# Expert phase: PSUM placement and waits for the gate and down matmul outputs

A Trainium2 kernel in raw Bass, reviewed for correctness before it was run.

## The reference

~~~python
import numpy as np
import jax
import jax.numpy as jnp
def _softmax(x, axis=-1):
    return jax.nn.softmax(x, axis=axis)
def _gelu(x):
    return jax.nn.gelu(x, approximate=True)
def _silu(x):
    return jax.nn.silu(x)
def _sigmoid(x):
    return jax.nn.sigmoid(x)
def _layernorm(x, axis=-1, eps=1e-05):
    m = jnp.mean(x, axis=axis, keepdims=True)
    v = jnp.var(x, axis=axis, keepdims=True)
    return (x - m) / jnp.sqrt(v + eps)
def _scatter_add(tgt, idx, src, axis=0):
    return tgt.at[idx].add(src)
def _segment_sum(src, seg, n):
    return jax.ops.segment_sum(src, seg, n)
kernel_name = 'mk_adaln_d1_jaxref_r8_812131'
def setup_inputs(seed: int=0):
    np.random.seed(seed)
    _w = jnp.asarray
    def _L0_attn_setup():
        import jax, jax.numpy as jnp
        import numpy as np
        DIM = 128
        HEADS = 16
        HEAD_DIM = DIM // HEADS
        def apply_rope(x):
            B, S, H, D = x.shape
            half = D // 2
            freqs = 1.0 / 10000.0 ** (jnp.arange(half, dtype=jnp.float32) / half)
            pos = jnp.arange(S, dtype=jnp.float32)
            angles = pos[:, None] * freqs[None, :]
            sin = jnp.sin(angles)[None, :, None, :]
            cos = jnp.cos(angles)[None, :, None, :]
            x1, x2 = (x[..., :half], x[..., half:])
            return jnp.concatenate([x1 * cos - x2 * sin, x1 * sin + x2 * cos], axis=-1)
        key = jax.random.key(seed)
        ks = jax.random.split(key, 5)
        x = jax.random.normal(ks[0], (2, 256, DIM), dtype=jnp.float32)
        s = 1.0 / np.sqrt(DIM)
        qkv_w = jax.random.uniform(ks[1], (3 * DIM, DIM), minval=-s, maxval=s, dtype=jnp.float32)
        qkv_b = jax.random.uniform(ks[2], (3 * DIM,), minval=-s, maxval=s, dtype=jnp.float32)
        proj_w = jax.random.uniform(ks[3], (DIM, DIM), minval=-s, maxval=s, dtype=jnp.float32)
        proj_b = jax.random.uniform(ks[4], (DIM,), minval=-s, maxval=s, dtype=jnp.float32)
        return {'x': x, 'qkv_w': qkv_w, 'qkv_b': qkv_b, 'proj_w': proj_w, 'proj_b': proj_b}
    _L0_attn_in = _L0_attn_setup()
    def _L0_ffn_setup():
        import jax, jax.numpy as jnp
        import numpy as np
        NUM_EXPERTS = 160
        TOP_K = 8
        ROUTED_SCALE = 2.5
        HIDDEN = 128
        INTER = 64
        key = jax.random.key(seed)
        ks = jax.random.split(key, 7)
        B, S = (1, 256)
        return {'hidden_states': jax.random.normal(ks[0], (B, S, HIDDEN), dtype=jnp.float32), 'router_w': jax.random.normal(ks[1], (NUM_EXPERTS, HIDDEN), dtype=jnp.float32) * 0.02, 'expert_bias': jnp.zeros((NUM_EXPERTS,), dtype=jnp.float32), 'w_gate': jax.random.normal(ks[2], (NUM_EXPERTS, INTER, HIDDEN), dtype=jnp.float32) * 0.02, 'w_down': jax.random.normal(ks[3], (NUM_EXPERTS, HIDDEN, INTER), dtype=jnp.float32) * 0.02, 'w_gate_shared': jax.random.normal(ks[4], (INTER, HIDDEN), dtype=jnp.float32) * 0.02, 'w_down_shared': jax.random.normal(ks[5], (HIDDEN, INTER), dtype=jnp.float32) * 0.02}
    _L0_ffn_in = _L0_ffn_setup()
    _L0_c = _w((lambda *s: np.random.randn(*s).astype(np.float32) * 0.05)(16, 128))
    _L0_wmod = _w((lambda *s: np.random.randn(*s).astype(np.float32) * 0.05)(128, 6 * 128) * 128 ** (-0.5))
    _d = {'L0_attn_x': _L0_attn_in['x'], 'L0_attn_qkv_w': _L0_attn_in['qkv_w'], 'L0_attn_qkv_b': _L0_attn_in['qkv_b'], 'L0_attn_proj_w': _L0_attn_in['proj_w'], 'L0_attn_proj_b': _L0_attn_in['proj_b'], 'L0_ffn_router_w': _L0_ffn_in['router_w'], 'L0_ffn_expert_bias': _L0_ffn_in['expert_bias'], 'L0_ffn_w_gate': _L0_ffn_in['w_gate'], 'L0_ffn_w_down': _L0_ffn_in['w_down'], 'L0_ffn_w_gate_shared': _L0_ffn_in['w_gate_shared'], 'L0_ffn_w_down_shared': _L0_ffn_in['w_down_shared'], 'L0_c': _L0_c, 'L0_wmod': _L0_wmod}
    _x0 = _d['L0_attn_x']
    _d['L0_attn_x'] = jax.random.normal(jax.random.fold_in(jax.random.key(seed), 1), (16, 512, 128), dtype=_x0.dtype)
    del _x0
    return _d
def reference(L0_attn_x, L0_attn_qkv_w, L0_attn_qkv_b, L0_attn_proj_w, L0_attn_proj_b, L0_ffn_router_w, L0_ffn_expert_bias, L0_ffn_w_gate, L0_ffn_w_down, L0_ffn_w_gate_shared, L0_ffn_w_down_shared, L0_c, L0_wmod):
    def _L0_attn_ref(x, qkv_w, qkv_b, proj_w, proj_b):
        import jax, jax.numpy as jnp
        import numpy as np
        DIM = 128
        HEADS = 16
        HEAD_DIM = DIM // HEADS
        def apply_rope(x):
            B, S, H, D = x.shape
            half = D // 2
            freqs = 1.0 / 10000.0 ** (jnp.arange(half, dtype=jnp.float32) / half)
            pos = jnp.arange(S, dtype=jnp.float32)
            angles = pos[:, None] * freqs[None, :]
            sin = jnp.sin(angles)[None, :, None, :]
            cos = jnp.cos(angles)[None, :, None, :]
            x1, x2 = (x[..., :half], x[..., half:])
            return jnp.concatenate([x1 * cos - x2 * sin, x1 * sin + x2 * cos], axis=-1)
        B, S, D = x.shape
        qkv = x @ qkv_w.T + qkv_b
        q, k, v = jnp.split(qkv, 3, axis=-1)
        q = q.reshape(B, S, HEADS, HEAD_DIM)
        k = k.reshape(B, S, HEADS, HEAD_DIM)
        v = v.reshape(B, S, HEADS, HEAD_DIM)
        q = apply_rope(q)
        k = apply_rope(k)
        scale = 1.0 / np.sqrt(HEAD_DIM)
        attn = jnp.einsum('bqhd,bkhd->bhqk', q, k) * scale
        mask = jnp.triu(jnp.ones((S, S), dtype=bool), k=1)
        attn = jnp.where(mask[None, None], -1000000000.0, attn)
        attn = jax.nn.softmax(attn, axis=-1)
        out = jnp.einsum('bhqk,bkhd->bqhd', attn, v).reshape(B, S, D)
        return out @ proj_w.T + proj_b
    def _L0_ffn_ref(hidden_states, router_w, expert_bias, w_gate, w_down, w_gate_shared, w_down_shared):
        import jax, jax.numpy as jnp
        import numpy as np
        NUM_EXPERTS = 160
        TOP_K = 8
        ROUTED_SCALE = 2.5
        HIDDEN = 128
        INTER = 64
        B, S, H = hidden_states.shape
        x = hidden_states.reshape(-1, H)
        T = x.shape[0]
        logits = x @ router_w.T + expert_bias[None, :]
        probs = jax.nn.sigmoid(logits)
        top_w, top_idx = jax.lax.top_k(probs, TOP_K)
        top_w = top_w / (jnp.sum(top_w, axis=-1, keepdims=True) + 1e-09)
        top_w = top_w * ROUTED_SCALE
        combine = jnp.zeros((T, NUM_EXPERTS), dtype=x.dtype)
        combine = combine.at[jnp.arange(T)[:, None], top_idx].set(top_w)
        h1 = jax.nn.silu(jnp.einsum('th,eih->eti', x, w_gate))
        h1w = h1 * combine.T[:, :, None]
        routed = jnp.einsum('eti,ehi->th', h1w, w_down)
        shared = jax.nn.silu(x @ w_gate_shared.T) @ w_down_shared.T
        return (routed + shared).reshape(B, S, H)
    x = L0_attn_x
    mod = (_silu(L0_c) @ L0_wmod).reshape(L0_c.shape[0], 6, 1, -1)
    sa, ca, ga, sb, cb, gb = (mod[:, 0], mod[:, 1], mod[:, 2], mod[:, 3], mod[:, 4], mod[:, 5])
    ga = (2 * (ga >= 0) - 1) * jnp.maximum(jnp.abs(ga), 0.25)
    gb = (2 * (gb >= 0) - 1) * jnp.maximum(jnp.abs(gb), 0.25)
    h = _layernorm(x, axis=-1) * (1 + ca) + sa
    x = x + ga * _L0_attn_ref(h, L0_attn_qkv_w, L0_attn_qkv_b, L0_attn_proj_w, L0_attn_proj_b)
    h = _layernorm(x, axis=-1) * (1 + cb) + sb
    x = x + gb * _L0_ffn_ref(h, L0_ffn_router_w, L0_ffn_expert_bias, L0_ffn_w_gate, L0_ffn_w_down, L0_ffn_w_gate_shared, L0_ffn_w_down_shared)
    return x
_drawn_inputs = setup_inputs
def setup_inputs(seed=0):
    import zlib
    import numpy as np
    out = dict(_drawn_inputs(seed))
    spreads = {'L0_ffn_expert_bias': (0.0, 0.8)}
    factors = {'L0_attn_qkv_w': 5.559,
     'L0_attn_qkv_b': 6.662,
     'L0_attn_proj_w': 4.401,
     'L0_attn_proj_b': 4.331,
     'L0_ffn_router_w': 8.0,
     'L0_ffn_w_gate': 8.0,
     'L0_ffn_w_down': 8.0,
     'L0_ffn_w_gate_shared': 8.0,
     'L0_ffn_w_down_shared': 8.0,
     'L0_c': 3.022,
     'L0_wmod': 2.897}
    for name, (base, spread) in spreads.items():
        noise = np.random.default_rng([zlib.crc32(name.encode()), seed]).standard_normal(out[name].shape)
        drawn = base * np.exp(spread * noise) if base else spread * noise
        out[name] = jnp.asarray(drawn.astype(out[name].dtype))
    for name, factor in factors.items():
        out[name] = (out[name] * factor).astype(out[name].dtype)
    return out
~~~

## The kernel before

This version passed the check below.

Parts that the change does not touch are left out, as marked.

~~~python
from contextlib import ExitStack
import concourse.bass as bass
import concourse.mybir as mybir
from concourse.alu_op_type import AluOpType as ALU
F32, BF16, I32, U32 = mybir.dt.float32, mybir.dt.bfloat16, mybir.dt.int32, mybir.dt.uint32
ACT = mybir.ActivationFunctionType
AX = mybir.AxisListType
P = 128
NB, S, D = 16, 512, 128
NT = S // P
H, HD = 16, 8
NE, TOPK, INTER = 160, 8, 64
GRP = 4
PAGED = 14
FULL = NB - PAGED
SPAN = S * TOPK // P
NPAGE = NE + PAGED * SPAN
NGRP = NPAGE // GRP
PCOL = -(-PAGED * SPAN // P)
PAIRS = NE // 2
WIDE = 32
NWIDE = NE // WIDE
SLOTS = 8
MAXROW = 48
Q_RUNS = ((0, (0, 0, 0)), (3, (1, 1)), (5, (2,)))
K_RUNS = ((0, (0, 1, 2)), (3, (0, 1)), (5, (0,)))
EPS = 1e-5
SCALE = 1.0 / HD ** 0.5
NEG = -3.0e38
WROW = INTER + D
PACK = GRP * INTER + GRP * D // 2
TAKEN = float(2 ** 18)
TILES = 7
DEEP = 8
AHEAD = 4
SWITCH = 50
LEFT = 20
# ... lines 38 to 65 left out
def build(nc, x, wts, brow, wexp, wpack, wds, const, constb, restb, constd, out):
    with ExitStack() as ctx:
        def sb(name, shape, dt=F32):
            return ctx.enter_context(nc.sbuf_tensor(name, shape, dt))
        def sem(name):
            return ctx.enter_context(nc.semaphore(name))
        qd = nc.dram_tensor("q_stacks", (NB, 2, 64, 8 * S), BF16, kind="Internal").ap()
        kd = nc.dram_tensor("k_stacks", (NB, 2, 64, 8 * S), BF16, kind="Internal").ap()
        pages = nc.dram_tensor("pages", (NPAGE * P, D), F32, kind="Internal").ap()
        results = nc.dram_tensor("results", (NPAGE * P, D), F32, kind="Internal").ap()
        eb_d = nc.dram_tensor("eb_parts", (1, 3 * NE), BF16, kind="Internal").ap()
        ends_d = nc.dram_tensor("page_ends", (1, PAGED * NE), F32, kind="Internal").ap()
        table_d = nc.dram_tensor("page_table", (PCOL * P,), I32, kind="Internal").ap()
# ... lines 79 to 174 left out
        bank = [ctx.enter_context(nc.psum_tensor(f"bank{i}", [P, 512], F32)) for i in range(8)]
        MX, ST, PV, MA, MB = bank[0:2], bank[2:5], bank[5], bank[6], bank[7]
# ... lines 177 to 208 left out
        SETDONE = 7
# ... lines 210 to 289 left out
        MODDONE = 11
# ... lines 291 to 300 left out
        ZG = 4
        ZN = SPAN // GRP // ZG
# ... lines 303 to 305 left out
        def clear(e, z):
            dst = pages[bass.ds(z * (ZG * GRP * P), ZG * GRP * P), :].rearrange("(b p r) c -> p b (r c)", b=ZG, p=P)
            src = free_rows[:, :, :].rearrange("p (o r) c -> p o (r c)", o=1).broadcast_to([P, ZG, GRP * D])
            e.dma_start(dst, src).then_inc(s_zfill, 16)
        def first_clears():
            return [{"sp": lambda e, z=z: [e.wait_ge(s_set, SETDONE - 1), clear(e, z)]} for z in range(Z0)]
        def clears(n):
            return [{"sp": lambda e, z=z: clear(e, z)} for z in range(zeros(n - 1), zeros(n))]
        def pre(n):
# ... lines 315 to 361 left out
            for w, prev in (("q", None), ("k", "q")):
# ... lines 363 to 401 left out
                def store(e, w=w):
                    pre_g.wait(e, w + "_3", n)
                    stacks = (qd if w == "q" else kd)[bass.ds(n, 1)].rearrange("o a r (g t) -> (o a) r g t", t=S)
                    for first, parts in (Q_RUNS if w == "q" else K_RUNS):
                        m = len(parts)
                        for par in range(2):
                            dst = stacks[par, first * 8:(first + m) * 8].rearrange("(s r) g t -> (r g) s t", s=m)
                            src = part[w][par * 64:(par + 1) * 64, parts[0]:parts[0] + (1 if w == "q" else m), :]
                            e.dma_start(dst, src.broadcast_to([64, m, S]) if w == "q" and m > 1 else src) \
                             .then_inc(s_store[w], 16)
                steps.append({"pe": proj_a, "dve": rope_a})
# ... lines 413 to 429 left out
        UNITS = 10
# ... lines 431 to 434 left out
        MAX_PIECES = (((3, 0),), ((2, 0), (0, 3 * P)), ((1, 0), (1, 2 * P)))
        EXP_PIECES = (((0, 0),), ((1, 0), (3, 3 * P)), ((2, 0), (2, 2 * P)))
# ... lines 437 to 446 left out
        def max_unit(n, g):
            c, u = divmod(g, UNITS)
            par = 1 - u % 2
            rows_ = slice(64 * par, 64 * par + 64)
            pieces = unit_half(u, MAX_PIECES)
            def begin(e):
# ... lines 453 to 477 left out
            def reduce(e):
                e.wait_ge(s_mxp, n * 4 * UNITS + g + 1)
                if g == 0:
                    fin_d.wait(e, "i0", n - 1)
                at = (u % 4 // 2 * 16 + par * 8 + 2 * c + u // 4) if u < 8 else 32 + 4 * par + c
                e.tensor_reduce(block_max[:, at, :], MX[g % 2][:, :].rearrange("p (k t) -> p k t", t=P),
                                AX.X, ALU.max).then_inc(s_mxd, 1)
            return begin, step, len(pieces) + 2, reduce
        def max_end(n):
# ... lines 487 to 518 left out
            def store(e):
                wait(e, s_fina, n + 1)
                for par in range(2):
                    dst = qd[bass.ds(n, 1), par].rearrange("o r t -> (o r) t")[MAXROW:MAXROW + 3, :]
                    e.dma_start(dst.rearrange("r (g t) -> g r t", t=P),
                                rmax_T[32 * par:32 * par + 32, :].rearrange("g (r t) -> g r t", t=P)) \
                     .then_inc(s_mstore, 16)
            return split, turn, keep, store
        def stack(d, n, c):
            return d[bass.ds(n, 1)].rearrange("o a r t -> (o a r) t")[:, 2 * c * S:(2 * c + 2) * S]
        def exp_place(h, par, j):
            if j == 2:
                return 8 + par, 2 * P * h
            return (0 if j == 0 else 4) + 2 * h + par, 3 * P if j == 3 else 0
        def exp_loads(n, quads):
            def load(e, c):
# ... lines 535 to 539 left out
        def exp_unit(n, g):
            c, u = divmod(g, UNITS)
            par = u % 2
            rows_ = slice(64 * par, 64 * par + 64)
            pieces = unit_half(u, EXP_PIECES)
            prev = 3 if g >= 3 else g + 4 * UNITS - max(k for k in range(4 * UNITS) if k % 3 == g % 3)
# ... lines 546 to 569 left out
            def expo(e):
                e.wait_ge(s_exp, n * 4 * UNITS + g + 1)
                if u == 0:
                    wait(e, s_pv, 4 * n + c - 1)
                slot = (c % 2) * UNITS + exp_place(pieces[0][0], par, pieces[0][1])[0]
                e.activation(prob[:, slot, :], ST[g % 3][:, :], ACT.Exp, scale=SCALE).then_inc(s_exa, 1)
            return begin, step, len(pieces) + 2, expo
# ... lines 577 to 632 left out
        LAG = 0
# ... lines 634 to 701 left out
        def to_logits(n):
            steps = []
            P_, A_, D_, G_ = (post_p, post_a, post_d, post_g) if n < PAGED else (full_p, full_a, full_d, full_g)
# ... lines 705 to 788 left out
        def picks(n):
            P_, A_, D_, G_ = (post_p, post_a, post_d, post_g) if n < PAGED else (full_p, full_a, full_d, full_g)
# ... lines 791 to 825 left out
        def post(n):
            steps = to_logits(n)
            P_, A_, D_, G_ = post_p, post_a, post_d, post_g
# ... lines 829 to 1070 left out
        SH_UP, SH_DOWN = bank[5], [bank[6], bank[5]]
        def shared():
            up_steps, down_steps = [], []
            for m in range(NB // 2):
# ... lines 1075 to 1086 left out
                def act(e, m=m, b=b):
                    e.wait_ge(s_shu, m + 1)
                    wait(e, s_shd, m - 1)
                    e.activation(hs[b][:, :], SH_UP[:, :], ACT.Silu).then_inc(s_sha, 1)
                def scale(e, m=m, b=b):
                    if m == 0:
# ... lines 1093 to 1118 left out
        PRE_AT = (0.021, 0.061, 0.15, 0.207, 0.274, 0.36, 0.422, 0.474, 0.481, 0.553, 0.611, 0.636, 0.688, 0.751)
        PRE_LATE = (0.017, 0.031, 0.035, 0.035, 0.033, 0.069, 0.03, 0.035, 0.042, 0.023, 0.035, 0.027, 0.027, 0.049)
        FIRST_AT = (0.535, 0.548, 0.573, 0.646, 0.668, 0.721, 0.723, 0.729, 0.776, 0.796, 0.85, 0.851, 0.859, 0.909,
                    0.91, 0.939, 0.964)
        FIRST_LATE = (0.005, 0.016, 0.021, 0.009, 0.025, 0.025, 0.004, 0.024, 0.016, 0.026, 0.002, 0.027, 0.018,
                      0.042, 0.008, 0.016, 0.017)
        SECOND_AT = (0.018, 0.059, 0.101, 0.175, 0.175, 0.175, 0.19, 0.236, 0.261, 0.265, 0.305, 0.405, 0.444, 0.49)
        SECOND_LATE = (0.018, 0.008, 0.054, 0.018, 0.001, 0.023, 0.024, 0.014, 0.03, 0.031, 0.033, 0.027, 0.018,
                       0.031)
        def turn_a(i):
            streams = []
            if i >= -1:
                streams.append((core(i), 0.0, 0.98, 0.95))
            if 0 <= i < NB:
                _, end_turn, end_keep, end_store = max_end(i)
                streams.append(([{"pe": end_turn, "act": end_keep, "sp": end_store}], 0.015, 0.015))
                streams.append((exp_loads(i, (0,)), 0.03, 0.03))
                streams.append((exp_loads(i, (1,)), 0.28, 0.28))
                streams.append((exp_loads(i, (2,)), 0.53, 0.53))
                streams.append((exp_loads(i, (3,)), 0.78, 0.78))
            if i <= 0:
                streams.append((first_clears()[(0, 1, 5)[i + 2]:(1, 5, Z0)[i + 2]], (0.6, 0.45, 0.2)[i + 2], 0.9))
                if i > -2:
                    streams.append((x_loads(2, 4) if i == -1 else x_loads(4, 9) + x_loads(9, NB), 0.1, 0.6))
            elif i < PAGED:
                streams.append((clears(i), 0.3, 0.7))
            if -2 < i < NB - 2:
                streams.append(([{"sp": lambda e: plain_rows(e, i + 2)}], 0.05, 0.05))
            if i == -2:
                streams.append((pre(0)[3:], 0.0, 0.52, 0.6))
                streams.append((max_loads(0, (0, 1)), 0.54, 0.56))
                streams.append((pre(1)[:AHEAD1], 0.57, 1.0, 0.6))
            elif i == -1:
                streams.append((pre(1)[AHEAD1:], 0.0, 0.28, 0.6))
                streams.append((max_loads(1, (0,)), 0.86, 0.86))
                streams.append((max_loads(1, (1,)), 0.98, 0.98))
            elif i < NB - 2:
                streams.append((pre(i + 2), PRE_AT, PRE_LATE))
                streams.append((max_loads(i + 2, (0, 1)), 0.87, 0.92))
            if i == NB - 1:
                streams.append(([gate_step(q) for q in range(4)], 0.05, 0.6))
                streams.append((table(), 0.55, 0.9))
                streams.append(([{"sp": picks_in}], 0.1, 0.1))
            if 2 <= i < PAGED + 2:
                streams.append((routing(i - 2)[HALF:], SECOND_AT, SECOND_LATE))
            elif i == NB:
                streams.append((routing(i - 2)[HALF:], 0.0, 0.46, 0.6))
            if 1 <= i <= PAGED:
                streams.append((routing(i - 1)[:HALF], FIRST_AT, FIRST_LATE))
            elif i == NB - 1:
                streams.append((routing(i - 1)[:HALF], 0.53, 0.98, 0.6))
            if 3 <= i < NB:
                streams.append(paced(scatters(i - 3)[SHARE:], i, 0.0, 0.4))
            if i == NB:
                streams.append((scatters(i - 3)[SHARE:], 0.0, 0.44))
            if 2 <= i < PAGED + 2:
                streams.append(paced(scatters(i - 2)[:SHARE], i, 0.52, 0.98))
            return merge(*streams)
        small = sb("small", [P, 3, PCOL])
        tab = ke[0:1, 1, :, :].rearrange("p a t -> p (a t)").bitcast(I32)
        table_i = sb("table_i", [P, PCOL], I32)
        ends_bc = shelf[:, :, :].rearrange("p a t -> p (a t)").bitcast(F32)
        select = c_all[0:3 * WIDE, 0:2 * S].bitcast(BF16)
        comb_T = [shelf[0:3 * WIDE, NWIDE * m:NWIDE * (m + 1), :] for m in range(FULL)]
        arena = prob[:, :, :].rearrange("p a b -> p (a b)")
        HALFD = DEEP // 2
        BASE = [UNITS * S * h for h in range(2)]
        w_flat = [arena[:, BASE[g // HALFD] + g % HALFD * GRP * WROW:][:, 0:GRP * WROW] for g in range(DEEP)]
        w_in = [w.rearrange("p (j w) -> p j w", j=GRP) for w in w_flat]
        x_flat = [arena[:, BASE[g // HALFD] + HALFD * GRP * WROW + g % HALFD * GRP * D:][:, 0:GRP * D] for g in range(DEEP)]
        x_in = [x_.rearrange("p (q c) -> p q c", q=GRP) for x_ in x_flat]
        x_T = [qe[:, i, :, :].rearrange("p h t -> p (h t)").bitcast(F32) for i in range(2)]
        h_g = [ke[:, 0, i, :].bitcast(F32) for i in range(2)] + [h_third[:, :]]
        y_sb = v_ext[:, :, :, :].rearrange("p t h d -> p (t h d)").rearrange("p (g j d) -> p g j d", g=4, j=GRP)
        y8 = vh[:, 0:PAGED, :].rearrange("p n t -> p (n t)").rearrange("p (i k d) -> p i k d", i=TILES, k=TOPK)
        o_sb = oT[:, :, :].rearrange("p a t -> p (a t)").rearrange("p (i d) -> p i d", d=D)
        s_wl = [sem(f"s_wl{g}") for g in range(DEEP)]
        s_xl = [sem(f"s_xl{g}") for g in range(DEEP)]
        s_ys = [sem(f"s_ys{g}") for g in range(4)]
        s_T, s_XT, s_G, s_H, s_Y, s_YD, s_YA = (sem(n) for n in ("s_T", "s_XT", "s_G", "s_H", "s_Y", "s_YD", "s_YA"))
        TABDONE = 2 * PCOL + 2
        def table():
            ends = ends_bc[:, 0:PAGED * NE]
            ends_junk = work[:, 3:6, :].rearrange("p a t -> p (a t)").bitcast(BF16)[:, 0:PAGED * NE]
            last_junk = work[:, 2, :].bitcast(BF16).rearrange("p (c n) -> p c n", n=2 * NB)[:, :, 0:PAGED]
            def load(e):
                e.wait_ge(s_mxd, NB * 4 * UNITS)
                e.wait_ge(s_rest, 32 * NB)
                for w in "qk":
                    e.wait_ge(s_store[w], 16 * 6 * NB)
                e.wait_ge(s_ends, 16 * PAGED)
                e.dma_start(ends, ends_d[0, :].partition_broadcast(P)).then_inc(s_tab, 16)
            def count(e, c):
                if c == 0:
                    e.wait_ge(s_tab, 16)
                    pre_a.wait(e, "k_2", NB - 1)
                    pre_g.wait(e, "k_3", NB - 1)
                wait(e, s_tabd, 2 * c)
                e.tensor_scalar(ends_junk, ends, page_no[:, c:c + 1], 0.0, ALU.is_le, ALU.add,
                                accum_out=small[:, 0, c:c + 1]).then_inc(s_tabd, 1)
                e.tensor_scalar(last_junk[:, c, :], ends.rearrange("p (n k) -> p n k", k=NE)[:, :, NE - 1],
                                page_no[:, c:c + 1], 0.0, ALU.is_le, ALU.add,
                                accum_out=small[:, 1, c:c + 1]).then_inc(s_tabd, 1)
            def expert(e):
                e.wait_ge(s_tabd, 2 * PCOL)
                e.scalar_tensor_tensor(out=small[:, 2, :], in0=small[:, 1, :], scalar=-float(NE),
                                       in1=small[:, 0, :], op0=ALU.mult, op1=ALU.add).then_inc(s_tabd, 1)
                e.wait_ge(s_tabd, 2 * PCOL + 1)
                e.tensor_scalar(table_i[:, :], small[:, 2, :], float(P), float((NE - 1) * P), ALU.mult, ALU.min) \
                 .then_inc(s_tabd, 1)
            def store(e):
                e.wait_ge(s_tabd, TABDONE)
                e.dma_start(table_d.rearrange("(c p) -> p c", p=P), table_i[:, :],
                            allow_slow_non_contiguous=True).then_inc(s_tab, 16)
            return [{"sp": load}] + [{"dve": lambda e, c=c: count(e, c)} for c in range(PCOL)] \
                + [{"dve": expert, "sp": store}]
        def table_in(e):
            e.wait_ge(s_tab, 32)
            e.dma_start(tab[:, 0:PAGED * SPAN], table_d[0:PAGED * SPAN].rearrange("(o c) -> o c", o=1)) \
             .then_inc(s_tab, 16)
        TX, GT, YP = bank[0:2], bank[2], bank[3:5]
        FIRST, SPREAD = 30, 32
        def b_rows(d, G):
            return d[bass.ds(G * GRP * P, GRP * P), :].rearrange("(p q) d -> p (q d)", q=GRP)
        def entry(G):
            return None if G < NE // GRP else G * GRP - NE
        def w_gate(G, j):
            return w_in[G % DEEP][:, j, 0:INTER] if entry(G) is not None else \
                w_flat[G % DEEP][:, j * INTER:(j + 1) * INTER]
        def w_down(G, j):
            half = slice(64 * (j % 2), 64 * (j % 2) + 64)
            at = GRP * INTER + (j // 2) * D
            return w_in[G % DEEP][half, j, INTER:WROW] if entry(G) is not None else w_flat[G % DEEP][half, at:at + D]
        def weights_in(G):
            return 16 * sum(1 if entry(g) is None else GRP for g in range(G % DEEP, G + 1, DEEP))
        def b_load(e, k):
            at = entry(4 * k)
            if at == 0:
                e.wait_ge(s_tab, 48)
            if at is not None:
                _, wrow = nc.values_load_multi_w_load_instructions(
                    tab[0:1, bass.ds(at, 4 * GRP)], engines=[mybir.EngineType.SP],
                    min_val=0, max_val=(NE - 1) * P,
                    skip_runtime_bounds_check_because="every entry is a count, at least 0, and cut at the last expert")
            for g in range(4):
                G = 4 * k + g
                wait(e, s_Y, G - DEEP + 1)
                if G >= DEEP:
                    e.wait_ge(s_xl[(G - AHEAD) % DEEP], 16 * ((G - AHEAD) // DEEP + 1))
                if at is None:
                    e.dma_start(w_flat[G % DEEP][:, 0:PACK], wpack[G * P:(G + 1) * P, :]).then_inc(s_wl[G % DEEP], 16)
                else:
                    for j in range(GRP):
                        e.dma_start(w_in[G % DEEP][:, j, :], wexp[bass.ds(wrow[g * GRP + j], P), :]) \
                         .then_inc(s_wl[G % DEEP], 16)
                if G >= DEEP:
                    rows_in(e, G)
        def rows_in(e, G):
            wait(e, s_T, G - DEEP + 1)
            e.dma_start(x_flat[G % DEEP], b_rows(pages, G)) \
             .then_inc(s_xl[G % DEEP], 16)
        def y_store(e, G):
            e.wait_ge(s_YD, G + 1)
            e.wait_ge(s_YA, G + 1)
            e.dma_start(b_rows(results, G), y_sb[:, G % 4, :, :].rearrange("p j d -> p (j d)")).then_inc(s_ys[G % 4], 16)
        def b_step(G):
            pe, dve, act = [], [], []
            def tr(e):
                e.wait_ge(s_xl[G % DEEP], 16 * (G // DEEP + 1))
                if G == 0:
                    e.wait_ge(s_mxd, NB * 4 * UNITS)
                wait(e, s_XT, G - 1)
                for q in range(GRP):
                    last = e.transpose(TX[G % 2][:, :].rearrange("d (p q) -> d q p", q=GRP)[:, q, :],
                                       x_in[G % DEEP][:, q, :], ident)
                last.then_inc(s_T, 1)
            def xt(e):
                e.wait_ge(s_T, G + 1)
                wait(e, s_G, G - 1)
                if G < SWITCH:
                    e.tensor_copy(x_T[G % 2], TX[G % 2][:, :]).then_inc(s_XT, 1)
                else:
                    e.wait_ge(s_XT, G)
                    e.activation(x_T[G % 2], TX[G % 2][:, :], ACT.Identity).then_inc(s_XT, 1)
            def gate(e, G=G - 1):
                e.wait_ge(s_XT, G + 1)
                e.wait_ge(s_wl[G % DEEP], weights_in(G))
                wait(e, s_H, G)
                if G == 0:
                    e.wait_ge(s_exa, NB * 4 * UNITS)
                for j in range(GRP):
                    half = 64 * (j % 2)
                    last = e.matmul(GT[half:half + 64, (j // 2) * P:(j // 2 + 1) * P],
                                    w_gate(G, j), x_T[G % 2][:, j * P:(j + 1) * P],
                                    start=True, stop=True)
                last.then_inc(s_G, 1)
            def silu(e, G=G - 1):
                e.wait_ge(s_G, G + 1)
                wait(e, s_Y, G - 2)
                e.activation(h_g[G % 3], GT[:, 0:2 * P], ACT.Silu).then_inc(s_H, 1)
            def down(e, G=G - 3):
                e.wait_ge(s_H, G + 1)
                wait(e, s_YD, G)
                wait(e, s_YA, G)
                for j in range(GRP):
                    half = 64 * (j % 2)
                    last = e.matmul(YP[j % 2][:, (j // 2) * D:(j // 2 + 1) * D],
                                    h_g[G % 3][half:half + 64, (j // 2) * P:(j // 2 + 1) * P],
                                    w_down(G, j), start=True, stop=True)
                last.then_inc(s_Y, 1)
            def y_out(e, par, s_mine, G=G - 3):
                e.wait_ge(s_Y, G + 1)
                wait(e, s_ys[G % 4], 16 * (G // 4))
                dst = y_sb[:, G % 4, par::2, :]
                src = YP[par][:, 0:2 * D].rearrange("p (j d) -> p j d", d=D)
                if par == 0 and G < SWITCH:
                    e.tensor_copy(dst, src).then_inc(s_mine, 1)
                else:
                    wait(e, s_mine, G)
                    e.activation(dst, src, ACT.Identity).then_inc(s_mine, 1)
            if 0 <= G - 3 < NGRP:
                pe.append(down)
                (dve if G - 3 < SWITCH else act).append(lambda e: y_out(e, 0, s_YD))
                act.append(lambda e: y_out(e, 1, s_YA))
            if 0 <= G - 1 < NGRP:
                pe.append(gate)
                act.append(silu)
            if G < NGRP:
                pe.append(tr)
                (dve if G < SWITCH else act).append(xt)
            if 0 <= G - 3 < NGRP:
                act.append(lambda e: y_store(e, G - 3))
            return {name: (lambda e, fs=fs: [f(e) for f in fs])
                    for name, fs in (("pe", pe), ("dve", dve), ("act", act)) if fs}
        s_gt = [sem(f"s_gt{i}") for i in range(TILES)]
        s_o = sem("s_o")
        sum_d = Events(sem("sum_d"), ["mul", "by4", "by2", "sum", "gate", "fin"])
        def ready(n):
            return NE // GRP + SPAN // GRP * (n + 1)
        def gathers(e, n):
            if n == 0:
                e.wait_ge(s_pos, 5)
            for g in range(4):
                e.wait_ge(s_ys[g], 16 * (ready(n) // 4))
            for t in range(NT):
                i, T = (n * NT + t) % TILES, n * NT + t
                if T < TILES:
                    e.wait_ge(s_shu, T + 1)
                sum_d.wait(e, "sum", T - TILES)
                for k in range(TOPK):
                    matmuls_at(e, gather_beat(T, k))
                    e.indirect_dma_start(
                        out=y8[:, i, k, :], out_offset=None, in_=results[0:ready(n) * GRP * P, :],
                        in_offset=bass.IndirectOffsetOnAxis(ap=pos_all[:, n, t * TOPK + k:t * TOPK + k + 1], axis=0),
                    ).then_inc(s_gt[i], 16)
        def weigh(e, T):
            n, t, i = T // NT, T % NT, T % TILES
            weights = wts_all[:, bass.ds(n, 1), t * TOPK:(t + 1) * TOPK].rearrange("p o (k c) -> p (o k) c", c=1)
            e.wait_ge(s_gt[i], 16 * TOPK * (T // TILES + 1))
            sum_d.done(e.tensor_tensor(y8[:, i, :, :], y8[:, i, :, :], weights.broadcast_to([P, TOPK, D]), ALU.mult), "mul")
        def combine(e, T):
            n, t, i = T // NT, T % NT, T % TILES
            if t == 0:
                e.wait_ge(s_shx, n // 2 * 2 + 2)
            sum_d.wait(e, "mul", T)
            sum_d.done(e.tensor_tensor(y8[:, i, 0:4, :], y8[:, i, 0:4, :], y8[:, i, 4:8, :], ALU.add), "by4")
            sum_d.wait(e, "by4", T)
            sum_d.done(e.tensor_tensor(y8[:, i, 0:2, :], y8[:, i, 0:2, :], y8[:, i, 2:4, :], ALU.add), "by2")
            sum_d.wait(e, "by2", T)
            sum_d.done(e.tensor_tensor(o_sb[:, T % 2, :], y8[:, i, 0, :], y8[:, i, 1, :], ALU.add), "sum")
            sum_d.wait(e, "sum", T)
            sum_d.done(e.tensor_tensor(o_sb[:, T % 2, :], o_sb[:, T % 2, :], gb(n), ALU.mult), "gate")
            sum_d.wait(e, "gate", T)
            sum_d.done(e.tensor_tensor(xtile(n, t), xtile(n, t), o_sb[:, T % 2, :], ALU.add), "fin")
        def put(e, n, t0, t1):
            sum_d.wait(e, "fin", n * NT + t1 - 1)
            e.dma_start(out[n, t0 * P:t1 * P, :].rearrange("(t p) d -> p t d", p=P), xr[:, n * NT + t0:n * NT + t1, :]) \
             .then_inc(s_o, 16)
        s_dw = [sem(f"s_dw{i}") for i in range(4)]
        s_sel, s_dg, s_dc, s_da, s_dm, s_dd = (sem(n) for n in ("s_sel", "s_dg", "s_dc", "s_da", "s_dm", "s_dd"))
        s_ua, s_up, s_ux = sem("s_ua"), sem("s_up"), sem("s_ux")
        FG, FC, FO = bank[5], bank[6], bank[7]
        fw = [on_att[:, 0, :], on_att[:, 1, :], h2[:, :, :].rearrange("p t d -> p (t d)"), h2T[:, :]]
        f_h, f_hw = [work[:, 0, :], work[:, 1, :]], [work[:, 2, :], work[:, 3, :]]
        f_out = onorm[:, :, :].rearrange("p t d -> p (t d)")
        def picks_in(e):
            pre_d.wait(e, "k_b", NB - 1)
            e.dma_start(select[:, :], constd).then_inc(s_sel, 16)
        def full_load(e, v):
            if v == 0:
                full_p.wait(e, "cT2", FULL - 1)
                e.wait_ge(s_scat, 16 * NT * TOPK * PAGED)
            wait(e, s_dd, 2 * (v - 4) + 2)
            first = v % (PAIRS // 2) * P
            e.dma_start(fw[v % 4], wpack[first:first + P, :]).then_inc(s_dw[v % 4], 16)
        def full_unit(u):
            m, j = divmod(u, PAIRS)
            v, c0 = u // 2, u % 2 * P
            def up(e):
                if u == 0:
                    e.wait_ge(s_shx, NB)
                    e.wait_ge(s_sel, 16)
                e.wait_ge(s_dw[v % 4], 16 * (v // 4 + 1))
                wait(e, s_da, u)
                if m > 0 and j == 1:
                    e.wait_ge(s_ux, m)
                e.matmul(FG[:, :], fw[v % 4][:, c0:c0 + P], vh[:, PAGED + m, :], start=True, stop=True).then_inc(s_dg, 1)
                wait(e, s_dm, u)
                if u == 0:
                    full_a.wait(e, "cT2", FULL - 1)
                g, k = divmod(j, WIDE // 2)
                e.matmul(FC[:, :], select[:, k * P:(k + 1) * P], comb_T[m][:, g, :], start=True, stop=True).then_inc(s_dc, 1)
            def act(e):
                if u == 0:
                    e.wait_ge(s_pos, 5)
                e.wait_ge(s_dg, u + 1)
                wait(e, s_dm, u - 1)
                e.activation(f_h[u % 2], FG[:, :], ACT.Silu).then_inc(s_da, 1)
            def scale(e):
                e.wait_ge(s_da, u + 1)
                e.wait_ge(s_dc, u + 1)
                wait(e, s_dd, u - 1)
                e.tensor_tensor(f_hw[u % 2], f_h[u % 2], FC[:, :], ALU.mult).then_inc(s_dm, 1)
            def down(e):
                e.wait_ge(s_dm, u + 1)
                if j == 0:
                    wait(e, s_ua, m)
                e.matmul(FO[:, :], fw[v % 4][:, GRP * INTER + c0:GRP * INTER + c0 + D], f_hw[u % 2],
                         start=(j == 0), stop=(j == PAIRS - 1)).then_inc(s_dd, 1)
            return up, act, scale, down
        def full_step(u):
            steps = {}
            if u < FULL * PAIRS:
                up, act, scale, _ = full_unit(u)
            if u == 0:
                return {"pe": up, "act": act, "dve": scale}
            down = full_unit(u - 1)[3]
            if u == FULL * PAIRS:
                return {"pe": down}
            return {"pe": lambda e: [up(e), down(e)], "act": act, "dve": scale}
        def full_end(m):
            def take(e):
                e.wait_ge(s_dd, (m + 1) * PAIRS)
                wait(e, s_up, m)
                e.activation(f_out, FO[:, :], ACT.Identity, scale=mcol(5, PAGED + m)).then_inc(s_ua, 1)
            def turn(e):
                e.wait_ge(s_ua, m + 1)
                e.wait_ge(s_da, min((m + 1) * PAIRS + 1, FULL * PAIRS))
                for t in range(NT):
                    last = e.transpose(FG[:, t * P:(t + 1) * P], f_out[:, t * P:(t + 1) * P], ident)
                last.then_inc(s_up, 1)
            def add(e):
                e.wait_ge(s_up, m + 1)
                e.tensor_tensor(seq(PAGED + m), seq(PAGED + m), FG[:, :].rearrange("p (t d) -> p t d", d=D), ALU.add) \
                 .then_inc(s_ux, 1)
            return {"act": take, "pe": turn, "dve": add}
        def full_put(e, m):
            e.wait_ge(s_ux, m + 1)
            e.dma_start(out[PAGED + m].rearrange("(t p) d -> p t d", p=P), seq(PAGED + m)).then_inc(s_o, 16)
        def spread_rows(e):
            t = [work[:, b, 0:PAGED * NT * TOPK].rearrange("p (n k) -> p n k", k=NT * TOPK).bitcast(I32) for b in range(3)]
            p_ = pos_all[:, :, :].bitcast(I32)
            e.wait_ge(s_gbp, 4)
            e.tensor_scalar(t[0], p_, 9, 9, ALU.logical_shift_right, ALU.logical_shift_left).then_inc(s_pos, 1)
            e.tensor_scalar(t[1], p_, 127, 2, ALU.bitwise_and, ALU.logical_shift_left).then_inc(s_pos, 1)
            e.tensor_scalar(t[2], p_, 7, 3, ALU.logical_shift_right, ALU.bitwise_and).then_inc(s_pos, 1)
            e.wait_ge(s_pos, 3)
            e.tensor_tensor(t[0], t[0], t[1], ALU.add).then_inc(s_pos, 1)
            e.wait_ge(s_pos, 4)
            e.tensor_tensor(p_, t[0], t[2], ALU.add).then_inc(s_pos, 1)
        shared_at = {}
        for k, st in enumerate(shared()):
            shared_at.setdefault(SPREAD + 2 + 7 * k // 4, []).append(st)
        OPEN, LASTG = SPREAD + 31, NGRP + 2
        units = FULL * PAIRS
        def place_of(u):
            return OPEN + u * (LASTG - OPEN) // (units - LEFT) if u < units - LEFT else LASTG + 1
        def fetch_at(T):
            return 52 + 2 * T
        def sum_at(T):
            return fetch_at(T) + 3
        order = []
        u = T = W = 0
        for G in range(NGRP + 3):
            order.append(("group", G))
            while u < units and place_of(u) <= G:
                order.append(("unit", u))
                u += 1
            if T < W and sum_at(T) < G:
                order.append(("sum", T))
                T += 1
            if W < PAGED * NT and sum_at(W) <= G:
                order.append(("weigh", W))
                W += 1
        while T < PAGED * NT or u <= units:
            for _ in range(8 if W == PAGED * NT - NT else 3):
                if u <= units:
                    order.append(("unit", u))
                    u += 1
            if T < W:
# ... lines 1519 to 1526 left out
        TAIL = beat_of["group", NGRP + 2] + 2
# ... lines 1528 to 1603 left out
def kernel(L0_attn_x, L0_attn_qkv_w, L0_attn_qkv_b, L0_attn_proj_w, L0_attn_proj_b, L0_ffn_router_w,
# ... lines 1605 to 1611 left out
    qkv_w, qkv_b = a(L0_attn_qkv_w), a(L0_attn_qkv_b)
    h2, par, d = np.arange(8), np.arange(2), np.arange(HD)
    order = ((2 * h2[None, None, :] + par[:, None, None]) * HD + d[None, :, None]).reshape(-1)
    turned = ((2 * h2[None, None, :] + par[:, None, None]) * HD + ((d + HD // 2) % HD)[None, :, None]).reshape(-1)
    wq, wk, wv = qkv_w[0:D], qkv_w[D:2 * D], qkv_w[2 * D:3 * D]
    bq, bk, bv = qkv_b[0:D], qkv_b[D:2 * D], qkv_b[2 * D:3 * D]
# ... lines 1618 to 1632 left out
    const = np.concatenate([cos, sin, np.eye(P), np.tile(np.arange(NE), (P, 1)), page_no], axis=1).astype(np.float32)
    r, c = np.arange(P)[:, None], np.arange(P)[None, :]
    pick_lo = np.tile(np.eye(P // 2, P), (2, 1))
# ... lines 1636 to 1643 left out
    constd = np.tile(np.arange(WIDE)[:, None, None] == pick[None], (3, 1, 1)).reshape(3 * WIDE, -1).astype(ml_dtypes.bfloat16)
    constb = np.concatenate([np.eye(P), (r < c) + TAKEN * (r == c), np.ones((P, P)), pick_lo, np.roll(pick_lo, P // 2, axis=1), np.tile(late, (2, 1)),
                             np.roll(np.tile(late, (2, 1)), P // 2, axis=1)], axis=1).astype(ml_dtypes.bfloat16)
# ... lines 1647 to 1650 left out
    ins = [nc.dram_tensor(k, v.shape, mybir.dt.from_np(v.dtype), kind="ExternalInput").ap()
           for k, v in arrays.items()]
    out = nc.dram_tensor("out", (NB, S, D), F32, kind="ExternalOutput").ap()
# ... lines 1654 to 1656 left out
~~~

## The change

The paged expert loop used only columns 0 to 255 of its gate bank `GT` and its two down banks `YP`, so each group's matmuls had to wait until the previous group's results were read out. The change puts even groups in the lower half of each bank and odd groups in the upper half. The waits on `s_H`, `s_YD` and `s_YA` are relaxed by one group. The tensor engine can then start group G while the scalar and vector engines still evacuate group G-1.

~~~diff
--- before.py
+++ after.py
@@ -1302,36 +1302,36 @@
                     e.activation(x_T[G % 2], TX[G % 2][:, :], ACT.Identity).then_inc(s_XT, 1)
             def gate(e, G=G - 1):
                 e.wait_ge(s_XT, G + 1)
                 e.wait_ge(s_wl[G % DEEP], weights_in(G))
-                wait(e, s_H, G)
+                wait(e, s_H, G - 1)
                 if G == 0:
                     e.wait_ge(s_exa, NB * 4 * UNITS)
                 for j in range(GRP):
                     half = 64 * (j % 2)
-                    last = e.matmul(GT[half:half + 64, (j // 2) * P:(j // 2 + 1) * P],
+                    last = e.matmul(GT[half:half + 64, (2 * (G % 2) + j // 2) * P:(2 * (G % 2) + j // 2 + 1) * P],
                                     w_gate(G, j), x_T[G % 2][:, j * P:(j + 1) * P],
                                     start=True, stop=True)
                 last.then_inc(s_G, 1)
             def silu(e, G=G - 1):
                 e.wait_ge(s_G, G + 1)
                 wait(e, s_Y, G - 2)
-                e.activation(h_g[G % 3], GT[:, 0:2 * P], ACT.Silu).then_inc(s_H, 1)
+                e.activation(h_g[G % 3], GT[:, 2 * (G % 2) * P:2 * (G % 2 + 1) * P], ACT.Silu).then_inc(s_H, 1)
             def down(e, G=G - 3):
                 e.wait_ge(s_H, G + 1)
-                wait(e, s_YD, G)
-                wait(e, s_YA, G)
+                wait(e, s_YD, G - 1)
+                wait(e, s_YA, G - 1)
                 for j in range(GRP):
                     half = 64 * (j % 2)
-                    last = e.matmul(YP[j % 2][:, (j // 2) * D:(j // 2 + 1) * D],
+                    last = e.matmul(YP[j % 2][:, (2 * (G % 2) + j // 2) * D:(2 * (G % 2) + j // 2 + 1) * D],
                                     h_g[G % 3][half:half + 64, (j // 2) * P:(j // 2 + 1) * P],
                                     w_down(G, j), start=True, stop=True)
                 last.then_inc(s_Y, 1)
             def y_out(e, par, s_mine, G=G - 3):
                 e.wait_ge(s_Y, G + 1)
                 wait(e, s_ys[G % 4], 16 * (G // 4))
                 dst = y_sb[:, G % 4, par::2, :]
-                src = YP[par][:, 0:2 * D].rearrange("p (j d) -> p j d", d=D)
+                src = YP[par][:, 2 * (G % 2) * D:2 * (G % 2 + 1) * D].rearrange("p (j d) -> p j d", d=D)
                 if par == 0 and G < SWITCH:
                     e.tensor_copy(dst, src).then_inc(s_mine, 1)
                 else:
                     wait(e, s_mine, G)
~~~

## The check

The check is the build for the chip, then a run in the instruction-level simulator with its race detector on. The run must end, and the outputs must be finite and agree with the reference within bounds. The ways it can end:

A. it passes
B. a data race: two accesses to the same memory (SBUF, PSUM or DRAM) that nothing orders, a PSUM bank conflict among them
C. a semaphore race: a wait that different increments can meet, or an increment or clear that is not ordered with a wait and can change what the wait sees
D. deadlock or hang: instructions wait on each other for ever, whether the build finds the cycle, the simulator stops, or the run times out
E. NaN or inf turns up in an output or on the way
F. wrong values: finite, but they differ from the reference by more than the check allows
G. a read of memory that was never written or still holds another tile's data, or an access out of bounds
H. the build refuses the kernel: no space, an operand or instruction that the hardware rules do not allow, or a check of the builder such as low-precision accumulation
I. the chip stops the program with an error

## The review, before the run

**Column arithmetic, safe.** `NGRP` is 608/4 = 152. For even G, gate writes `GT` columns 0:256, and for odd G it writes 256:512. `silu` reads `2 * (G % 2) * P : 2 * (G % 2 + 1) * P`, which is the same range. `down` and `y_out` match in the same way, with D = P = 128. Every matmul output stays inside one 512-column bank.

**Reuse of the same half, safe.** Gate(G) waits for `s_H` >= G-1, so silu(G-2), the last reader of that half, is done. Down(G) waits for `s_YD` and `s_YA` >= G-1, so both y_out(G-2) are done. No element is overwritten before it is read.

**Written bits, safe.** `start=True` clears bits over the whole bank in the written quadrants, but it clears no data. Every matmul here is a complete group (`start=True, stop=True`). The old code already let j=2 clear the bits of j=0 before the read.

**First use of the upper halves, safe.** Banks 2 to 4 were `ST`. Gate(0) waits for `s_exa` at `NB * 4 * UNITS`, and every later gate and down follows it on the tensor engine.

**SBUF buffers, unchanged.**
- `h_g[G % 3]` is guarded by silu's `wait(e, s_Y, G - 2)`.
- `x_T[G % 2]` is guarded by xt's `wait(e, s_G, G - 1)`.
- `y_sb[:, G % 4]` is guarded by `s_ys`.

**Semaphores, safe.** Only thresholds fell and increments are unchanged, so no new cycle can form. The handover of `s_YD` and `s_XT` at `SWITCH` still waits for the earlier engine's count. A threshold of zero or below was already passed to `wait` elsewhere.

**Bank sharing, least trusted.** The halves of one bank are disjoint bytes, but they are the same bank on the same partitions. The Trainium skill's PSUM page says that two engines on one bank and quadrant at once collide even at disjoint columns. It says that ordering must go by bank and quadrant, not by address. The old waits supplied that order and the new ones remove it.

Gate(1) against silu(0):
- silu(0) on the scalar engine reads `GT[:, 0:256]` on all 128 partitions after `s_G` >= 1.
- Gate(1) writes columns 256:512 on partitions 0–63 and 64–127. Its `wait(e, s_H, 0)` orders nothing.
- Its other waits are `s_XT` >= 2, set by xt(1) on the vector engine, and `s_wl`. xt(1) depends on tr(1), not on silu(0).
- The down preceding gate(G) on the tensor engine is down(G-2), which proves only silu(G-2).

So nothing orders the write and the read.

Down(G) against y_out(G-1):
- Down(G) waits for `s_H` >= G+1. silu(G) is in the scalar engine's step G+1, while y_out(G-1) is in step G+2.
- Between down(G-1) and down(G) the tensor engine runs gate(G+1) and tr(G+2). They need xt(G+1) and xt(G), which precede y_out(G-1) on the vector engine.

So `YP[0]` may be read by the vector engine and `YP[1]` by the scalar engine while the tensor engine writes the other half. Other work on those engines can delay an evacuation enough to make the overlap real.

The rest of the phase keeps engines apart by whole banks. `TX[G % 2]` alternates banks. `YP[j % 2]` gives the two evacuating engines, and the two row halves of `down`, a bank each. Only this change relies on columns for separation.

The change passes only if the race detector compares bytes rather than banks. In that case the values are right.

Chances: A 22, B 71, C 2, D 1, E 0.5, F 1.5, G 1, H 0.5, I 0.5.

Forecast: B

## The result

The version failed with a data race.

~~~text
PsumBankConflict: PSUM bank conflict (core 0): PE WRITE(bank2) and the earlier Activation READ(bank2) both use PSUM bank 2, partitions 0-31, and nothing orders them: the earlier instruction is Activation instruction #1025 and engine PE is only synchronized with Activation instructions through #1024. Two engines may not access one 2048-byte PSUM bank within the same 32-partition quadrant at the same time, reads included and whether or not their bytes overlap (here partitions 0-127 on Activation and 0-63 on PE): the bank is one single-ported RAM per partition and the hardware does not arbitrate. On trn2 the NEFF runs to completion and NRT reports TRAINIUM_NC_ERROR_TYPE_PSUM_COLLISION (NRT_EXEC_COMPLETED_WITH_ERR, code 1004), a colliding read can return corrupted data and a colliding Activation or DVE write is mostly dropped; measured for every pairing of a PE write, an Activation read or write and a DVE read or write in one block, clean across quadrants and across banks. Order the two with a semaphore wait, or put them on different banks. (neuron-cc's scheduler fences such pairs, in a pass concourse does not run; Tile serializes the accesses to each PSUM bank.)
Prior Instruction I-30487 : ACT Activation wait:S[s_G]>=1 out=[dt.float32@ke_set:[[1024, 128], [1, 256]]] in=[dt.float32@bank2_set:[[512, 128], [1, 256]], 0, 1, 0] func=ActivationFunctionType.Silu  update:S[s_H]++1
Current Instruction I-18109 :  PE Matmult wait:S[s_wl1]>=16 out=[dt.float32@bank2_set+256:[[512, 64], [1, 128]]] in=[dt.float32@qe_set+512:[[1024, 128], [1, 128]], dt.float32@prob_set+768:[[10240, 128], [1, 64]]] start_tensor_calc=True stop_tensor_calc=True tile_size=(128, 64) tile_position=(0, 0) 
~~~

## The repair

A later version passed the same check. Against the failing version:

~~~diff
--- before.py
+++ after.py
@@ -1230,19 +1230,19 @@
                 e.wait_ge(s_tabd, TABDONE)
                 e.dma_start(table_d.rearrange("(c p) -> p c", p=P), table_i[:, :],
                             allow_slow_non_contiguous=True).then_inc(s_tab, 16)
             return [{"sp": load}] + [{"dve": lambda e, c=c: count(e, c)} for c in range(PCOL)] \
                 + [{"dve": expert, "sp": store}]
         def table_in(e):
             e.wait_ge(s_tab, 32)
             e.dma_start(tab[:, 0:PAGED * SPAN], table_d[0:PAGED * SPAN].rearrange("(o c) -> o c", o=1)) \
              .then_inc(s_tab, 16)
-        TX, GT, YP = bank[0:2], bank[2], bank[3:5]
+        TX, GT, YP = bank[0], bank[1:3], bank[3:5]
         FIRST, SPREAD = 30, 32
         def b_rows(d, G):
             return d[bass.ds(G * GRP * P, GRP * P), :].rearrange("(p q) d -> p (q d)", q=GRP)
         def entry(G):
             return None if G < NE // GRP else G * GRP - NE
         def w_gate(G, j):
             return w_in[G % DEEP][:, j, 0:INTER] if entry(G) is not None else \
                 w_flat[G % DEEP][:, j * INTER:(j + 1) * INTER]
         def w_down(G, j):
@@ -1281,62 +1281,62 @@
             e.wait_ge(s_YD, G + 1)
             e.wait_ge(s_YA, G + 1)
             e.dma_start(b_rows(results, G), y_sb[:, G % 4, :, :].rearrange("p j d -> p (j d)")).then_inc(s_ys[G % 4], 16)
         def b_step(G):
             pe, dve, act = [], [], []
             def tr(e):
                 e.wait_ge(s_xl[G % DEEP], 16 * (G // DEEP + 1))
                 if G == 0:
                     e.wait_ge(s_mxd, NB * 4 * UNITS)
-                wait(e, s_XT, G - 1)
+                wait(e, s_XT, G)
                 for q in range(GRP):
-                    last = e.transpose(TX[G % 2][:, :].rearrange("d (p q) -> d q p", q=GRP)[:, q, :],
+                    last = e.transpose(TX[:, :].rearrange("d (p q) -> d q p", q=GRP)[:, q, :],
                                        x_in[G % DEEP][:, q, :], ident)
                 last.then_inc(s_T, 1)
             def xt(e):
                 e.wait_ge(s_T, G + 1)
                 wait(e, s_G, G - 1)
                 if G < SWITCH:
-                    e.tensor_copy(x_T[G % 2], TX[G % 2][:, :]).then_inc(s_XT, 1)
+                    e.tensor_copy(x_T[G % 2], TX[:, :]).then_inc(s_XT, 1)
                 else:
                     e.wait_ge(s_XT, G)
-                    e.activation(x_T[G % 2], TX[G % 2][:, :], ACT.Identity).then_inc(s_XT, 1)
+                    e.activation(x_T[G % 2], TX[:, :], ACT.Identity).then_inc(s_XT, 1)
             def gate(e, G=G - 1):
                 e.wait_ge(s_XT, G + 1)
                 e.wait_ge(s_wl[G % DEEP], weights_in(G))
                 wait(e, s_H, G - 1)
                 if G == 0:
                     e.wait_ge(s_exa, NB * 4 * UNITS)
                 for j in range(GRP):
                     half = 64 * (j % 2)
-                    last = e.matmul(GT[half:half + 64, (2 * (G % 2) + j // 2) * P:(2 * (G % 2) + j // 2 + 1) * P],
+                    last = e.matmul(GT[G % 2][half:half + 64, (j // 2) * P:(j // 2 + 1) * P],
                                     w_gate(G, j), x_T[G % 2][:, j * P:(j + 1) * P],
                                     start=True, stop=True)
                 last.then_inc(s_G, 1)
             def silu(e, G=G - 1):
                 e.wait_ge(s_G, G + 1)
                 wait(e, s_Y, G - 2)
-                e.activation(h_g[G % 3], GT[:, 2 * (G % 2) * P:2 * (G % 2 + 1) * P], ACT.Silu).then_inc(s_H, 1)
+                e.activation(h_g[G % 3], GT[G % 2][:, 0:2 * P], ACT.Silu).then_inc(s_H, 1)
             def down(e, G=G - 3):
                 e.wait_ge(s_H, G + 1)
-                wait(e, s_YD, G - 1)
-                wait(e, s_YA, G - 1)
+                wait(e, s_YD, G)
+                wait(e, s_YA, G)
                 for j in range(GRP):
                     half = 64 * (j % 2)
-                    last = e.matmul(YP[j % 2][:, (2 * (G % 2) + j // 2) * D:(2 * (G % 2) + j // 2 + 1) * D],
+                    last = e.matmul(YP[j % 2][:, (j // 2) * D:(j // 2 + 1) * D],
                                     h_g[G % 3][half:half + 64, (j // 2) * P:(j // 2 + 1) * P],
                                     w_down(G, j), start=True, stop=True)
                 last.then_inc(s_Y, 1)
             def y_out(e, par, s_mine, G=G - 3):
                 e.wait_ge(s_Y, G + 1)
                 wait(e, s_ys[G % 4], 16 * (G // 4))
                 dst = y_sb[:, G % 4, par::2, :]
-                src = YP[par][:, 2 * (G % 2) * D:2 * (G % 2 + 1) * D].rearrange("p (j d) -> p j d", d=D)
+                src = YP[par][:, 0:2 * D].rearrange("p (j d) -> p j d", d=D)
                 if par == 0 and G < SWITCH:
                     e.tensor_copy(dst, src).then_inc(s_mine, 1)
                 else:
                     wait(e, s_mine, G)
                     e.activation(dst, src, ACT.Identity).then_inc(s_mine, 1)
             if 0 <= G - 3 < NGRP:
                 pe.append(down)
                 (dve if G - 3 < SWITCH else act).append(lambda e: y_out(e, 0, s_YD))
                 act.append(lambda e: y_out(e, 1, s_YA))
~~~

## Which parts matter

Each of these was run through the same check:

- only the part of the repair at lines 1239 to 1239 (from `TX, GT, YP = bank[0:2], bank[2], bank[3:5]`) of the failing version: was refused by the build ("IndexError: too many indices for AP: access pattern is 1-dimensional, but 2 were indexed /   line 1595, in f: run(name, e, tail()) /   line 65, in run: step[eng_name](eng)")
- only the part of the repair at lines 1311 to 1311 (from `last = e.matmul(GT[half:half + 64, (2 * (G % 2) + j // 2) * P:(2 * (G `) of the failing version: was refused by the build ("IndexError: too many indices for AP: access pattern is 1-dimensional, but 2 were indexed /   line 1595, in f: run(name, e, tail()) /   line 65, in run: step[eng_name](eng)")
- only the part of the repair at lines 1318 to 1325 (from `e.activation(h_g[G % 3], GT[:, 2 * (G % 2) * P:2 * (G % 2 + 1) * P], A`) of the failing version: was refused by the build ("IndexError: too many indices for AP: access pattern is 1-dimensional, but 2 were indexed /   line 1595, in f: run(name, e, tail()) /   line 65, in run: step[eng_name](eng)")
- the repair without its part at lines 1290 to 1292 (from `wait(e, s_XT, G - 1)`) of the failing version: was refused by the build ("IndexError: too many indices for AP: access pattern is 1-dimensional, but 2 were indexed /   line 1595, in f: run(name, e, tail()) /   line 65, in run: step[eng_name](eng)")
- the repair without its part at lines 1299 to 1302 (from `e.tensor_copy(x_T[G % 2], TX[G % 2][:, :]).then_inc(s_XT, 1)`) of the failing version: was refused by the build ("IndexError: too many indices for AP: access pattern is 1-dimensional, but 2 were indexed /   line 1595, in f: run(name, e, tail()) /   line 65, in run: step[eng_name](eng)")
- the repair without its part at lines 1333 to 1333 (from `src = YP[par][:, 2 * (G % 2) * D:2 * (G % 2 + 1) * D].rearrange("p (j `) of the failing version: gave wrong values ("output 0 (16, 512, 128): relative error 4.751e+07 (under 2e-2 is asked for); farthest at (7, 392, 1): 545870976.0 for 0.4795503318309784")

## Why

**The fault.** Gate and silu share one bank, `GT = bank[2]`. The change separates consecutive groups by columns only: gate writes `GT[half:half + 64, (2 * (G % 2) + j // 2) * P:...]`. At the same time it lowers gate's wait from `wait(e, s_H, G)` to `wait(e, s_H, G - 1)`. The old wait made gate(G) follow silu(G-1). The new one makes it follow only silu(G-2).

**The message, counted out.**
- The prior instruction is a Silu waiting for `s_G` >= 1, so it is silu(0). It reads 256 columns of bank 2 from column 0 on all partitions.
- The current instruction is a matmul waiting for `s_wl1` >= 16. `weights_in(1)` is 16 and `G % DEEP` is 1.
- Its operands are `qe_set+512`, which is `x_T[1]`, and `prob_set+768`, which is `w_flat[1]` (`GRP * WROW` = 768). Its output starts at bank 2 column 256 on 64 partitions. That is gate(1), j = 0.

For G = 1 the lowered wait is `wait(e, s_H, 0)`, which silu(0) need not meet. Gate(1)'s other waits are `s_XT` >= 2 and `s_wl`. The first comes from xt(1) on the vector engine, which depends on tr(1) and not on silu(0).

The tensor engine is therefore known to be past scalar-engine instruction #1024, and silu(0) is #1025. The bytes are disjoint, but the bank and the quadrants of partitions 0–63 are shared. Which wait supplies #1024 is not shown.

**What cures it.** Three edits go together:
- `GT` becomes `bank[1:3]`.
- Gate writes `GT[G % 2]`.
- Silu reads `GT[G % 2]`.

Gate keeps `wait(e, s_H, G - 1)`. That is now enough, because silu(G-2) is the last reader of that bank and silu(G-1) reads the other one. This removes the shared bank rather than silencing the check.

**What pays for the bank.** `TX` shrinks to `bank[0]`, so tr(G) would write the bank that xt(G-1) reads. Raising tr's wait to `wait(e, s_XT, G)` states their order in tr itself. By the code shown the order already held: gate(G-1) precedes tr(G) in the tensor engine's step and waits for the same `s_XT` >= G. No run isolates this edit.

**The YP lines.** The repair returns the down matmuls to columns 0:256 and the waits to `s_YD` and `s_YA` at G. In the failing version down(G) and y_out(G-1) also shared banks 3 and 4, and nothing in `b_step` orders them. The tool stopped at the gate, so no run shows that conflict. A version with the gate repaired and the YP half left as it was: not run.

**What the partial runs decide.** Five of the six end in the same IndexError. One bank indexed as if it were a list, `TX[G % 2]` or `GT[G % 2]`, loses a dimension. They show that the edits depend on each other and say nothing about the race.

The sixth leaves out the `src` line. Its run reached the output comparison with wrong values and no bank conflict. For odd G, y_out then reads columns 256:512 while down writes 0:256. So that line has no part in the race and only has to match down's columns.

**Not settled.** Restoring only the three old waits while keeping the half-bank columns would order both pairs by the code. It was not run.

## On a chip

The Trainium skill's PSUM page says that a tensor-engine write and a scalar-engine read of one bank and quadrant at the same time collide even at disjoint columns: the run ends with status 1004 and the read can return wrong data. The harm would occur whenever gate(G) actually overlaps silu(G-1), which no wait in `b_step` prevents before G = 50; no chip run of this kernel is shown.

## The review in hindsight

The forecast was right and named the exact pair that the tool reported: "Gate(1) against silu(0)". The deciding step was to stop treating the two halves as separate resources: "The halves of one bank are disjoint bytes, but they are the same bank on the same partitions." The review then closed the escape routes by listing gate(1)'s remaining waits, "Its `wait(e, s_H, 0)` orders nothing", and by showing that the preceding down(G-2) proves only silu(G-2).

Its second suspicion, down(G) against y_out(G-1), follows from the step order in `b_step`, and the repair reverts those lines. No run shows that conflict firing, so it stands as reasoning from code. No real flaw appears in the traced waits.

## What to carry to other kernels

When a change double-buffers PSUM by splitting a bank into column halves and relaxes the waits by one trip, check each relaxed wait against the bank and quadrant, not the columns. The Trainium skill's PSUM page says that two engines in one bank and quadrant at the same time collide even at disjoint columns. Overlap of a matmul with the evacuation of the previous result needs a second bank, or quadrants that the reader does not touch. If that bank is taken from another double buffer, check that its writer still follows the last reader of the bank that is left; the repair raises the wait of `TX`'s writer by one trip, an order that gate(G-1) before it on the tensor engine already gave.
